# A change to a kernel

A Trainium2 kernel in Tile for eight cores. Each change is traced through the code before it is run; then its result is given, and at the end why.

## The inputs

From the reference program:

~~~python
kernel_name = 'mk_cond_seq_d2_seqx_r2_972a48'
~~~

The reference program's inputs, by name, type and shape, before any split over the cores:

~~~text
x: bfloat16 [8, 512, 512]
cond_256: bfloat16 [8, 128]
L0_cond_attn_gamma_w: bfloat16 [512, 128]
L0_cond_attn_beta_w: bfloat16 [512, 128]
L0_cond_W_q: bfloat16 [512, 512]
L0_cond_W_k: bfloat16 [512, 512]
L0_cond_W_v: bfloat16 [512, 512]
L0_cond_W_o: bfloat16 [512, 512]
L0_cond_attn_alpha_w: bfloat16 [512, 128]
L0_cond_ffn_gamma_w: bfloat16 [512, 128]
L0_cond_ffn_beta_w: bfloat16 [512, 128]
L0_cond_gate_w: bfloat16 [2048, 512]
L0_cond_hidden_w: bfloat16 [2048, 512]
L0_cond_out_w: bfloat16 [512, 2048]
L0_cond_out_b: bfloat16 [512]
L0_cond_ffn_alpha_w: bfloat16 [512, 128]
L1_cond_norm_w: bfloat16 [512, 128]
L1_cond_up_w: bfloat16 [4096, 512]
L1_cond_down_w: bfloat16 [512, 2048]
~~~

## The kernel

This version passes the check below. Lines that stand in the diff are not repeated here, as marked.

~~~python
from concourse import mybir
import concourse.bass as bass
from concourse.masks import make_identity
AF = mybir.ActivationFunctionType
ALU = mybir.AluOpType
AX = mybir.AxisListType
ET = mybir.EngineType
BF = mybir.dt.bfloat16
F16 = mybir.dt.float16
F32 = mybir.dt.float32
def input_shard_spec():
    return {
        "x": (("core_a", "core_b", "hbm"), None, None),
        "cond_256": (("core_a", "core_b", "hbm"), None),
    }
def kernel(tc, ins, outs):
    nc = tc.nc
    P = 128
    SC = float((16 / 512) ** 0.5)
    x = ins["x"]
    cond = ins["cond_256"]
    out = outs[0]
    from contextlib import ExitStack
    with ExitStack() as es:
# ... lines 25 to 44 stand in the diff
        load_mod("L0_cond_attn_beta_w")
# ... lines 46 to 52 stand in the diff
        outT = wp.tile([P, 16, 512], BF, name="w_out")
        dnT = wp.tile([P, 16, 512], BF, name="w_dn")
# ... lines 55 to 62 stand in the diff
            return f
        def thunk_cols(dst, key, c0, n):
# ... lines 65 to 99 stand in the diff
                nc.vector.tensor_scalar(out=cv[:, 16:20], in0=pc[:, 0:4], scalar1=1.0, scalar2=None, op0=ALU.add)
            else:
# ... lines 102 to 302 stand in the diff
            for t in range(4):
                cc.remote_dma_broadcast_einops(every[t], mine[:, t, :], remote_sem=sems[t], repeat="R p f -> S p R f")
            for t in range(4):
                cc.wait_inc(sems[t], 16, acquire=[every[t]])
        for t in range(4):
            nc.sync.dma_start(out=out[:, t * 128:(t + 1) * 128, :].rearrange("r p d -> p r d"), in_=every[t])
~~~

## The check

Each version is built for the chip and then run in the instruction-level simulator with its race detector on. The run must end, and the outputs must be finite and agree with the reference within bounds. A version can fail by a data race, a semaphore race, a deadlock, NaN or inf, wrong values, a read of memory that it has not written, or a refusal by the build. The simulator fills memory that was never written with NaN and refuses most reads of bytes that still belong to an earlier tile. Tile gives a tile its slot at its first write; tiles of one tag take their slots in the order in which the code first writes them, while other ready work may be reordered; a deadlock over slots is found when the kernel is built. The race detector takes semaphore waits and drains, with what follows from them, as order. Queue order serves between TensorE's matmuls and transposes, except in the row-tile case below; on another engine it does not order a compute instruction's write after an earlier compute instruction's read, whatever the distance. It also counts as data races, when nothing orders them, two engines on one PSUM bank and 32-partition quadrant, reads included; two matmuls from different row tiles of one tiling mode into one bank and quadrant; and two Pool instructions in which different Q7 cores both read or both write the same 16 partitions, the cores being counted from each operand's start partition. A wait on an engine's compute instruction covers its earlier compute instructions. Most reads of SBUF or PSUM bytes last written under another tensor's name are refused, padding included.

## Change 1, to the kernel above

~~~diff
--- before.py
+++ after.py
@@ -25,20 +25,20 @@
         wp = es.enter_context(tc.sbuf_pool(name="wp", bufs=1))
         sp = es.enter_context(tc.sbuf_pool(name="sp", bufs=1))
         rp = es.enter_context(tc.sbuf_pool(name="rp", bufs=2))
-        pp = es.enter_context(tc.sbuf_pool(name="pp", bufs=3))
-        ps_s = es.enter_context(tc.psum_pool(name="ps_s", bufs=3))
+        pp = es.enter_context(tc.sbuf_pool(name="pp", bufs=4))
+        ps_s = es.enter_context(tc.psum_pool(name="ps_s", bufs=2))
         ps_o = es.enter_context(tc.psum_pool(name="ps_o", bufs=1))
         ps_t = es.enter_context(tc.psum_pool(name="ps_t", bufs=1))
-        ps_m = es.enter_context(tc.psum_pool(name="ps_m", bufs=3))
-        es.enter_context(tc.manual_schedule(engines={ET.SP}))
+        ps_m = es.enter_context(tc.psum_pool(name="ps_m", bufs=2))
+        es.enter_context(tc.manual_schedule())
         xs = sp.tile([P, 4, 512], BF, name="xs")
         tT = sp.tile([P, 1], BF, name="tT")
-        nc.scalar.dma_start(out=xs[:], in_=x[0].rearrange("(t p) d -> p t d", p=P))
         nc.scalar.dma_start(out=tT[:], in_=cond.rearrange("b c -> c b"))
+        nc.sync.dma_start(out=xs[:], in_=x[0].rearrange("(t p) d -> p t d", p=P))
         outb = sp.tile([P, 512], BF, name="outb")
         modw = {}
         def load_mod(key):
-            t = sp.tile([P, 512], BF, tag="modw", bufs=4, name="mw_" + key)
+            t = sp.tile([P, 512], BF, tag="mw" + ("C" if "attn_alpha" in key else "A" if "gamma" in key or "alpha" in key else "B"), name="mw_" + key)
             nc.sync.dma_start_transpose(out=t[:].rearrange("p (a r) -> p a r", a=1), in_=ins[key][:, :])
             modw[key] = t
         load_mod("L0_cond_attn_gamma_w")
@@ -46,7 +46,8 @@
         def wtile(key, rows):
             return wp.tile([P, 4, rows], BF, name="w_" + key)
         wA = wp.tile([P, 4, 4, 512], BF, tag="wA", name="wA")
-        WqT, WkT, WvT, WoT = (wA[:, i] for i in range(4))
+        WoT = wp.tile([P, 4, 512], BF, name="w_o")
+        WqT, WkT, WvT = (wA[:, i] for i in range(3))
         gT = wtile("gate", 2048)
         hT_w = wtile("hid", 2048)
         upT = wtile("up", 4096)
@@ -55,8 +56,6 @@
         nc.sync.dma_start_transpose(out=WqT, in_=ins["L0_cond_W_q"][:, :])
         nc.sync.dma_start_transpose(out=WkT, in_=ins["L0_cond_W_k"][:, :])
         nc.sync.dma_start_transpose(out=WvT, in_=ins["L0_cond_W_v"][:, :])
-        nc.sync.dma_start_transpose(out=WoT, in_=ins["L0_cond_W_o"][:, :])
-        load_mod("L0_cond_attn_alpha_w")
         def thunk_rows(dst, key, r0, n):
             def f():
                 nc.sync.dma_start_transpose(out=dst[:, :, r0:r0 + n], in_=ins[key][r0:r0 + n, :])
@@ -65,35 +64,44 @@
             def f():
                 nc.sync.dma_start_transpose(out=dst[:, c0:c0 + n, :], in_=ins[key][:, c0 * 128:(c0 + n) * 128])
             return f
-        queue = []
-        queue.append(lambda: [load_mod(k) for k in ("L0_cond_ffn_gamma_w", "L0_cond_ffn_beta_w", "L0_cond_ffn_alpha_w", "L1_cond_norm_w")])
+        def mods(*keys):
+            return lambda: [load_mod(k) for k in keys]
+        load = {}
+        def when(n, *fs):
+            load.setdefault(n, []).extend(fs)
+        G = lambda r, n: thunk_rows(gT, "L0_cond_gate_w", r, n)
+        H = lambda r, n: thunk_rows(hT_w, "L0_cond_hidden_w", r, n)
+        U = lambda r, n: thunk_rows(upT, "L1_cond_up_w", r, n)
+        when(-1, mods("L0_cond_attn_alpha_w"), lambda: nc.sync.dma_start_transpose(out=WoT[:], in_=ins["L0_cond_W_o"][:, :]), G(0, 512))
+        when(3, mods("L0_cond_ffn_gamma_w", "L0_cond_ffn_beta_w"))
+        when(5, H(0, 512))
+        when(9, G(512, 512))
+        when(13, H(512, 512))
+        when(17, G(1024, 512))
+        when(19, H(1024, 512))
+        when(21, G(1536, 512))
+        when(23, H(1536, 512))
+        when(31, mods("L0_cond_ffn_alpha_w", "L1_cond_norm_w"), thunk_cols(outT, "L0_cond_out_w", 0, 8), thunk_cols(outT, "L0_cond_out_w", 8, 8))
+        when(32, thunk_cols(dnT, "L1_cond_down_w", 0, 8), thunk_cols(dnT, "L1_cond_down_w", 8, 8))
         for i in range(4):
-            queue.append(thunk_rows(gT, "L0_cond_gate_w", i * 512, 512))
-            queue.append(thunk_rows(hT_w, "L0_cond_hidden_w", i * 512, 512))
-        for i in range(4):
-            queue.append(thunk_cols(outT, "L0_cond_out_w", i * 4, 4))
-        for i in range(8):
-            queue.append(thunk_rows(upT, "L1_cond_up_w", (i // 2) * 512 + (i % 2) * 2048, 512))
-        for i in range(4):
-            queue.append(thunk_cols(dnT, "L1_cond_down_w", i * 4, 4))
-        def pop(n):
-            for _ in range(n):
-                if queue:
-                    queue.pop(0)()
+            when(33, U(2048 + i * 512, 512), U(i * 512, 512))
+        mhalf = sp.tile([P, 4], F32, name="mhalf")
+        nc.gpsimd.memset(mhalf[:], -0.5)
         ident = sp.tile([P, P], F16, name="ident")
         make_identity(nc, ident[:])
-        mhalf = sp.tile([P, 4], F32, name="mhalf")
-        nc.gpsimd.memset(mhalf[:], -0.5)
         ones_f = sp.tile([P, P], F32, name="ones_f")
         nc.gpsimd.memset(ones_f[:], 1.0)
         m1536 = sp.tile([P, 1], F32, name="m1536")
         nc.gpsimd.memset(m1536[:], -1536.0)
         trep = sp.tile([P, P], BF, name="trep")
-        nc.vector.tensor_scalar(out=trep[:], in0=ones_f[:], scalar1=tT[:, 0:1], scalar2=None, op0=ALU.mult)
         nc.gpsimd.dma_start(out=outb[:], in_=ins["L0_cond_out_b"].rearrange("(a d) -> a d", a=1).broadcast_to([P, 512]))
+        def mm_tile(name):
+            return ps_m.tile([P, 512], F32, tag="mm", name=name)
+        def pair_tile(name):
+            return ps_s.tile([P, 2, 512], F32, tag="s", name=name)
         cv = sp.tile([P, 20], F32, name="cv")
         def modvec(i, key):
-            pc = ps_m.tile([P, 512], F32, tag="mm", name="pc")
+            pc = mm_tile("pc")
             for c in range(4):
                 nc.tensor.matmul(pc[:, c:c + 1], lhsT=modw[key][:, c * 128:(c + 1) * 128], rhs=tT[:, 0:1], start=True, stop=True)
             if i == 4:
@@ -102,201 +110,370 @@
                 nc.vector.tensor_copy(cv[:, 4 * i:4 * i + 4], pc[:, 0:4])
         def alphavec(key, name):
             a = sp.tile([P, 512], F32, name=name)
-            pc = ps_m.tile([P, 512], F32, tag="mm", name="pca")
+            pc = mm_tile("pca")
             nc.tensor.matmul(pc[:], lhsT=trep[:], rhs=modw[key][:], start=True, stop=True)
-            nc.scalar.copy(a[:], pc[:])
+            nc.vector.tensor_copy(a[:], pc[:])
             return a
-        def rstd_of(src, name):
+        h1T = sp.tile([P, 4, 512], F16, tag="hT", name="h1T")
+        xn0 = sp.tile([P, 4, 512], F16, tag="V", name="xn0")
+        ss0 = sp.tile([P, 8], F32, name="ss0")
+        for t in range(4):
             junk = rp.tile([P, 512], BF, tag="junk", name="junk")
-            ss = rp.tile([P, 2], F32, tag="ss", bufs=4, name="ss")
-            nc.scalar.activation(out=junk[:], in_=src, func=AF.Square, accum_out=ss[:, 0:1])
-            nc.gpsimd.tensor_scalar(out=ss[:, 1:2], in0=ss[:, 0:1], scalar1=1.0 / 512, scalar2=1e-6, op0=ALU.mult, op1=ALU.add)
-            rs = rp.tile([P, 1], F32, tag="rs", bufs=4, name="rs")
-            nc.gpsimd.tensor_tensor(out=rs[:], in0=ss[:, 1:2], in1=mhalf[:, 0:1], op=ALU.pow)
-            return rs
-        def norm_T(src_of, tiles, dst, col0, gcol, bcol):
-            n = len(tiles)
-            for i, t in enumerate(tiles):
-                rs = rstd_of(src_of(t), "n")
-                xn = rp.tile([P, 512], F16, tag="xn", name="xn")
-                nc.vector.tensor_scalar(out=xn[:], in0=src_of(t), scalar1=rs[:, 0:1], scalar2=None, op0=ALU.mult)
-                pt = ps_t.tile([P, 4, 128], F16, tag="pt", name="pt")
-                for c in range(4):
-                    nc.tensor.transpose(out=pt[:, c, :], in_=xn[:, c * 128:(c + 1) * 128], identity=ident[:])
-                for c in range(4):
-                    o = dst[:, c, col0 + i * 128:col0 + (i + 1) * 128]
-                    if bcol is None:
-                        nc.scalar.activation(out=o, in_=pt[:, c, :], func=AF.Copy, scale=cv[:, gcol + c:gcol + c + 1])
-                    else:
-                        nc.scalar.activation(out=o, in_=pt[:, c, :], func=AF.Identity, scale=cv[:, gcol + c:gcol + c + 1], bias=cv[:, bcol + c:bcol + c + 1])
+            if t % 2 == 0:
+                nc.scalar.activation(out=junk[:], in_=xs[:, t, :], func=AF.Square, accum_out=ss0[:, t:t + 1])
+            else:
+                nc.vector.tensor_tensor_reduce(out=junk[:], in0=xs[:, t, :], in1=xs[:, t, :], scale=1.0, scalar=0.0, op0=ALU.mult, op1=ALU.add, accum_out=ss0[:, t:t + 1])
+        nc.gpsimd.tensor_scalar(out=ss0[:, 4:8], in0=ss0[:, 0:4], scalar1=1.0 / 512, scalar2=1e-6, op0=ALU.mult, op1=ALU.add)
+        rs0 = sp.tile([P, 4], F32, name="rs0")
+        nc.gpsimd.tensor_tensor(out=rs0[:], in0=ss0[:, 4:8], in1=mhalf[:], op=ALU.pow)
+        nc.vector.tensor_scalar(out=trep[:], in0=ones_f[:], scalar1=tT[:, 0:1], scalar2=None, op0=ALU.mult)
         modvec(0, "L0_cond_attn_gamma_w")
         modvec(1, "L0_cond_attn_beta_w")
-        h1T = sp.tile([P, 4, 512], F16, tag="hT", name="h1T")
-        norm_T(lambda t: xs[:, t, :], range(4), h1T, 0, 0, 4)
+        for t in range(4):
+            if t == 3:
+                nc.scalar.activation(out=xn0[:, t, :], in_=xs[:, t, :], func=AF.Copy, scale=rs0[:, t:t + 1])
+            else:
+                nc.vector.tensor_scalar(out=xn0[:, t, :], in0=xs[:, t, :], scalar1=rs0[:, t:t + 1], scalar2=None, op0=ALU.mult)
+        for c2 in range(2):
+            ptp = pair_tile("pt0")
+            for c in (2 * c2, 2 * c2 + 1):
+                pt = ptp[:, c % 2, :].bitcast(F16)
+                for t in range(4):
+                    nc.tensor.transpose(out=pt[:, t * 128:(t + 1) * 128], in_=xn0[:, t, c * 128:(c + 1) * 128], identity=ident[:])
+                src = pt[:, 0:512]
+                if c % 2 == 0:
+                    nc.scalar.activation(out=h1T[:, c, :], in_=src, func=AF.Identity, scale=cv[:, c:c + 1], bias=cv[:, 4 + c:5 + c])
+                else:
+                    nc.vector.tensor_scalar(out=h1T[:, c, :], in0=src, scalar1=cv[:, c:c + 1], scalar2=cv[:, 4 + c:5 + c], op0=ALU.mult, op1=ALU.add)
+        for f in load[-1]:
+            f()
+        tab = {}
+        def at(n, kind, fn):
+            tab.setdefault((n, kind), []).append(fn)
         QT = sp.tile([P, 4, 512], F16, name="QT")
         KT = sp.tile([P, 4, 512], F16, name="KT")
         V = sp.tile([P, 4, 512], F16, tag="V", name="V")
-        def proj_q(g):
-            p = ps_m.tile([P, 512], F32, tag="mm", name="pq")
-            for c in range(4):
-                nc.tensor.matmul(p[:], lhsT=WqT[:, c, g * 128:(g + 1) * 128], rhs=h1T[:, c, :], start=c == 0, stop=c == 3)
-            nc.scalar.activation(out=QT[:, g, :], in_=p[:], func=AF.Copy, scale=SC)
-        def proj_k(g):
-            p = ps_m.tile([P, 512], F32, tag="mm", name="pk")
-            for c in range(4):
-                nc.tensor.matmul(p[:], lhsT=WkT[:, c, g * 128:(g + 1) * 128], rhs=h1T[:, c, :], start=c == 0, stop=c == 3)
-            nc.scalar.copy(KT[:, g, :], p[:])
-        def proj_v(t):
-            p = ps_m.tile([P, 512], F32, tag="mm", name="pv")
-            for c in range(4):
-                nc.tensor.matmul(p[:], lhsT=h1T[:, c, t * 128:(t + 1) * 128], rhs=WvT[:, c, :], start=c == 0, stop=c == 3)
-            nc.vector.tensor_copy(V[:, t, :], p[:])
+        st = {}
+        def proj(n, kind, g, evac):
+            def pe():
+                p = st[kind, g] = mm_tile("p" + kind)
+                for c in range(4):
+                    if kind == "v":
+                        nc.tensor.matmul(p[:], lhsT=h1T[:, c, g * 128:(g + 1) * 128], rhs=WvT[:, c, :], start=c == 0, stop=c == 3)
+                    else:
+                        W = WqT if kind == "q" else WkT
+                        nc.tensor.matmul(p[:], lhsT=W[:, c, g * 128:(g + 1) * 128], rhs=h1T[:, c, :], start=c == 0, stop=c == 3)
+            def ev():
+                p = st.pop((kind, g))
+                if kind == "q":
+                    nc.scalar.activation(out=QT[:, g, :], in_=p[:], func=AF.Copy, scale=SC)
+                else:
+                    d = KT if kind == "k" else V
+                    (nc.scalar.copy if evac == "act" else nc.vector.tensor_copy)(d[:, g, :], p[:])
+            if n is None:
+                pe()
+                ev()
+            else:
+                at(n, "pe", pe)
+                at(n + 1, "act" if kind == "q" else evac, ev)
+        proj(None, "q", 0, "act")
+        proj(None, "k", 0, "dve")
+        proj(0, "q", 1, "act")
+        proj(0, "k", 1, "dve")
+        proj(1, "v", 0, "dve")
+        proj(2, "q", 2, "act")
+        proj(2, "k", 2, "dve")
+        proj(3, "v", 1, "dve")
+        proj(4, "q", 3, "act")
+        proj(4, "k", 3, "dve")
+        proj(5, "v", 2, "dve")
+        proj(6, "v", 3, "dve")
         x1 = sp.tile([P, 4, 512], F32, name="x1")
         x2 = x1
         h2T = sp.tile([P, 4, 512], F16, name="h2T")
-        woF = sp.tile([P, 4, 512], F16, name="woF")
-        def attn_group(qt, g, rsum):
-            nm = rp.tile([P, 4], F32, tag="nm", bufs=4, name="nm")
-            pr = pp.tile([P, 4, 512], F16, tag="pr", name="pr")
-            for j in range(4):
-                s = ps_s.tile([P, 512], F32, tag="s", name="s")
-                nc.tensor.matmul(s[:], lhsT=QT[32 * j:32 * j + 32, g, qt * 128:(qt + 1) * 128], rhs=KT[32 * j:32 * j + 32, g, :], start=True, stop=True)
-                nc.vector.tensor_reduce(out=nm[:, j:j + 1], in_=s[:], axis=AX.X, op=ALU.max, negate=True)
-                nc.scalar.activation(out=pr[:, j, :], in_=s[:], func=AF.Exp, bias=nm[:, j:j + 1], scale=1.0, accum_out=rsum[:, 4 * g + j:4 * g + j + 1])
-            pT = pp.tile([P, 16, 128], F16, tag="pT", name="pT")
-            nc.sync.dma_start_transpose(out=pT[:], in_=pr[:].rearrange("p a b -> p (a b)"))
-            return pT
-        def av_group(po, g, pT):
-            for j in range(4):
-                h = 4 * g + j
-                for kt in range(4):
-                    nc.tensor.matmul(po[:, h * 32:(h + 1) * 32], lhsT=pT[:, j * 4 + kt, :], rhs=V[:, kt, h * 32:(h + 1) * 32], start=kt == 0, stop=kt == 3)
-        def attn_finish(qt, po, rsum):
-            rec = rp.tile([P, 16], F32, tag="rec", name="rec")
-            nc.vector.reciprocal(rec[:], rsum[:])
-            o = rp.tile([P, 512], F16, tag="xn", name="osb")
-            nc.vector.tensor_tensor(out=o[:].rearrange("p (h d) -> p h d", h=16), in0=po[:].rearrange("p (h d) -> p h d", h=16),
-                                    in1=rec[:].rearrange("p (h a) -> p h a", a=1).broadcast_to([P, 16, 32]), op=ALU.mult)
-            pt = ps_t.tile([P, 4, 128], F16, tag="pt", name="pto")
-            for c in range(4):
-                nc.tensor.transpose(out=pt[:, c, :], in_=o[:, c * 128:(c + 1) * 128], identity=ident[:])
-            oT = rp.tile([P, 4, 128], F16, tag="oT", name="oT")
-            nc.scalar.copy(oT[:], pt[:])
-            py = ps_m.tile([P, 512], F32, tag="mm", name="py")
-            for c in range(4):
-                nc.tensor.matmul(py[:], lhsT=oT[:, c, :], rhs=woF[:, c, :], start=c == 0, stop=c == 3)
-            nc.vector.tensor_tensor(out=x1[:, qt, :], in0=py[:], in1=xs[:, qt, :], op=ALU.add)
-        for g in range(4):
-            proj_q(g)
-            proj_k(g)
-        for t in range(4):
-            proj_v(t)
-        pop(1)
-        for qt in range(4):
-            rsum = rp.tile([P, 16], F32, tag="rsum", name="rsum")
-            po = ps_o.tile([P, 512], F32, tag="po", name="po")
-            for g in range(4):
-                pT = attn_group(qt, g, rsum)
-                av_group(po, g, pT)
-                pop(1 if qt < 3 else 2)
-            if qt == 0:
-                a_bc = alphavec("L0_cond_attn_alpha_w", "a_bc")
+        h3T = sp.tile([P, 4, 512], F16, tag="hT", name="h3T")
+        bc = {}
+        fb = sp.tile([P, 512], F32, name="fb")
+        at(8, "pe", lambda: bc.update(a=alphavec("L0_cond_attn_alpha_w", "a_bc")))
+        def ffmods():
+            modvec(2, "L0_cond_ffn_gamma_w")
+            modvec(3, "L0_cond_ffn_beta_w")
+        at(13, "pe", ffmods)
+        def late_mods():
+            bc.update(f=alphavec("L0_cond_ffn_alpha_w", "f_bc"))
+            modvec(4, "L1_cond_norm_w")
+            nc.gpsimd.tensor_tensor(out=fb[:], in0=outb[:], in1=bc["f"][:], op=ALU.mult)
+            nc.gpsimd.tensor_scalar(out=bc["f"][:], in0=bc["f"][:], scalar1=0.5, scalar2=None, op0=ALU.mult)
+        at(45, "pe", late_mods)
+        def add_fb(t):
+            return lambda: nc.gpsimd.tensor_tensor(out=x1[:, t, :], in0=x1[:, t, :], in1=fb[:], op=ALU.add)
+        for t in range(4):
+            at(46 + t, "dve", add_fb(t))
+        rsums = {}
+        pos = {}
+        pTs = {}
+        prs = {}
+        def s_pair(n):
+            i, half = n // 2, n % 2
+            qt, g = i // 4, i % 4
+            if half == 0:
+                prs[i] = pp.tile([P, 4, 512], F16, tag="pr", bufs=3, name="pr")
+            if i % 4 == 0 and half == 0:
+                rsums[qt] = rp.tile([P, 16], F32, tag="rsum", name="rsum")
+            s = pair_tile("s")
+            nm = rp.tile([P, 2], F32, tag="nm", bufs=4, name="nm")
+            for jj in range(2):
+                j = 2 * half + jj
+                nc.tensor.matmul(s[:, jj, :], lhsT=QT[32 * j:32 * j + 32, g, qt * 128:(qt + 1) * 128], rhs=KT[32 * j:32 * j + 32, g, :], start=True, stop=True)
+            nc.vector.tensor_reduce(out=nm[:], in_=s[:], axis=AX.X, op=ALU.max, negate=True)
+            return s, nm
+        def exp_pair(n, s, nm):
+            i, half = n // 2, n % 2
+            qt, g = i // 4, i % 4
+            for jj in range(2):
+                j = 2 * half + jj
+                nc.scalar.activation(out=prs[i][:, j, :], in_=s[:, jj, :], func=AF.Exp, bias=nm[:, jj:jj + 1], scale=1.0, accum_out=rsums[qt][:, 4 * g + j:4 * g + j + 1])
+            if half == 1:
+                pTs[i] = pp.tile([P, 16, 128], F16, tag="pT", bufs=4, name="pT")
+                nc.sync.dma_start_transpose(out=pTs[i][:], in_=prs.pop(i)[:].rearrange("p a b -> p (a b)"))
+        def av_group(i):
+            def f():
+                qt, g = i // 4, i % 4
+                if g == 0:
+                    pos[qt] = ps_o.tile([P, 512], F32, tag="po", name="po")
+                po, pT = pos[qt], pTs.pop(i)
+                for j in range(4):
+                    h = 4 * g + j
+                    for kt in range(4):
+                        nc.tensor.matmul(po[:, h * 32:(h + 1) * 32], lhsT=pT[:, j * 4 + kt, :], rhs=V[:, kt, h * 32:(h + 1) * 32], start=kt == 0, stop=kt == 3)
+            return f
+        for i in range(16):
+            at({0: 7, 1: 7, 2: 8}.get(i, 2 * i + 4), "pe", av_group(i))
+        def norm_chain(n, t, dst, gcol, bcol):
+            d = {}
+            def sq():
+                junk = rp.tile([P, 512], BF, tag="junk", name="junk")
+                ss = rp.tile([P, 2], F32, tag="ss", bufs=4, name="ss")
+                nc.scalar.activation(out=junk[:], in_=x1[:, t, :], func=AF.Square, accum_out=ss[:, 0:1])
+                nc.gpsimd.tensor_scalar(out=ss[:, 1:2], in0=ss[:, 0:1], scalar1=1.0 / 512, scalar2=1e-6, op0=ALU.mult, op1=ALU.add)
+                rs = d["rs"] = rp.tile([P, 1], F32, tag="rs", bufs=4, name="rs")
+                nc.gpsimd.tensor_tensor(out=rs[:], in0=ss[:, 1:2], in1=mhalf[:, 0:1], op=ALU.pow)
+            def xn():
+                x = d["xn"] = rp.tile([P, 512], F16, tag="xn", name="xn")
+                nc.vector.tensor_scalar(out=x[:], in0=x1[:, t, :], scalar1=d["rs"][:, 0:1], scalar2=None, op0=ALU.mult)
+            def tr():
+                pt = d["pt"] = ps_t.tile([P, 8, 128], F16, tag="pt", name="pt")
                 for c in range(4):
-                    nc.gpsimd.tensor_tensor(out=woF[:, c, :], in0=WoT[:, c, :], in1=a_bc[:], op=ALU.mult)
-                f_bc = alphavec("L0_cond_ffn_alpha_w", "f_bc")
-                modvec(2, "L0_cond_ffn_gamma_w")
-                modvec(3, "L0_cond_ffn_beta_w")
-                modvec(4, "L1_cond_norm_w")
-            attn_finish(qt, po, rsum)
-            norm_T(lambda t: x1[:, t, :], [qt], h2T, qt * 128, 8, 12)
-        pop(100)
-        fb = sp.tile([P, 512], F32, name="fb")
-        nc.gpsimd.tensor_tensor(out=fb[:], in0=outb[:], in1=f_bc[:], op=ALU.mult)
-        for c in range(16):
-            nc.gpsimd.tensor_tensor(out=outT[:, c, :].bitcast(F16), in0=outT[:, c, :], in1=f_bc[:], op=ALU.mult)
-        gtall = wp.tile([P, 2, 16, 256], BF, tag="wA", name="gtall")
-        def ffn(half):
-            t0 = half * 256
-            gt = gtall[:, half]
-            for fc in range(8):
-                pg = ps_m.tile([P, 2, 256], F32, tag="mm", name="pg")
-                ph = ps_m.tile([P, 2, 256], F32, tag="mm", name="ph")
-                for k in range(2):
-                    f = (fc * 2 + k) * 128
-                    for c in range(4):
-                        nc.tensor.matmul(pg[:, k, :], lhsT=gT[:, c, f:f + 128], rhs=h2T[:, c, t0:t0 + 256], start=c == 0, stop=c == 3)
-                sil = rp.tile([P, 2, 256], F32, tag="sil", name="sil")
-                nc.scalar.activation(out=sil[:], in_=pg[:], func=AF.Silu)
-                for k in range(2):
-                    f = (fc * 2 + k) * 128
-                    for c in range(4):
-                        nc.tensor.matmul(ph[:, k, :], lhsT=hT_w[:, c, f:f + 128], rhs=h2T[:, c, t0:t0 + 256], start=c == 0, stop=c == 3)
-                nc.vector.tensor_tensor(out=gt[:, fc * 2:fc * 2 + 2, :], in0=ph[:], in1=sil[:], op=ALU.mult)
-            for i in range(2):
-                t = half * 2 + i
-                xb = rp.tile([P, 512], F32, tag="xb", name="xb")
-                nc.gpsimd.tensor_tensor(out=xb[:], in0=x1[:, t, :], in1=fb[:], op=ALU.add)
-                py = ps_m.tile([P, 512], F32, tag="mm", name="pf")
+                    nc.tensor.transpose(out=pt[:, c, :], in_=d["xn"][:, c * 128:(c + 1) * 128], identity=ident[:])
+            def raw():
+                raw = rp.tile([P, 4, 128], F16, tag="raw", name="raw")
+                nc.scalar.copy(raw[:], d["pt"][:, 0:4, :])
+                for c in range(4):
+                    o = dst[:, c, t * 128:(t + 1) * 128]
+                    if bcol is None:
+                        nc.gpsimd.tensor_scalar(out=o, in0=raw[:, c, :], scalar1=cv[:, gcol + c:gcol + c + 1], scalar2=None, op0=ALU.mult)
+                    else:
+                        nc.gpsimd.tensor_scalar(out=o, in0=raw[:, c, :], scalar1=cv[:, gcol + c:gcol + c + 1], scalar2=cv[:, bcol + c:bcol + c + 1], op0=ALU.mult, op1=ALU.add)
+            at(n, "act", sq)
+            at(n + 1, "dve", xn)
+            at(n + 2, "pe", tr)
+            at(n + 3, "act", raw)
+        def attn_finish(qt, n):
+            d = {}
+            def nrm():
+                rec = rp.tile([P, 16], F32, tag="rec", name="rec")
+                nc.vector.reciprocal(rec[:], rsums[qt][:])
+                o = d["o"] = rp.tile([P, 512], F16, tag="xn", name="osb")
+                nc.vector.tensor_tensor(out=o[:].rearrange("p (h d) -> p h d", h=16), in0=pos[qt][:].rearrange("p (h d) -> p h d", h=16),
+                                        in1=rec[:].rearrange("p (h a) -> p h a", a=1).broadcast_to([P, 16, 32]), op=ALU.mult)
+            def tr():
+                pt = d["pt"] = ps_t.tile([P, 8, 128], F16, tag="pt", name="pto")
+                for c in range(4):
+                    nc.tensor.transpose(out=pt[:, c, :], in_=d["o"][:, c * 128:(c + 1) * 128], identity=ident[:])
+            def cp():
+                oT = d["oT"] = rp.tile([P, 4, 128], F16, tag="oT", name="oT")
+                nc.scalar.copy(oT[:], d["pt"][:, 0:4, :])
+            def op():
+                py = d["py"] = ps_t.tile([P, 512], F32, tag="pt", name="py")
+                for c in range(4):
+                    nc.tensor.matmul(py[:], lhsT=d["oT"][:, c, :], rhs=WoT[:, c, :], start=c == 0, stop=c == 3)
+            def res():
+                tmp = rp.tile([P, 512], F32, tag="tmp", name="tmp")
+                nc.vector.tensor_tensor(out=tmp[:], in0=d["py"][:], in1=bc["a"][:], op=ALU.mult)
+                nc.gpsimd.tensor_tensor(out=x1[:, qt, :], in0=tmp[:], in1=xs[:, qt, :], op=ALU.add)
+            at(n + 1, "dve", nrm)
+            at(n + 2, "pe", tr)
+            at(n + 3, "act", cp)
+            at(n + 3, "pe", op)
+            at(n + 4, "dve", res)
+            norm_chain(n + 5, qt, h2T, 8, 12)
+        gtall = wp.tile([P, 4, 16, 128], BF, name="gtall", tag="wA")
+        def ffn_chunk(t, fc, n, n2):
+            t0 = t * 128
+            d = {}
+            def mm(key, W):
+                def f():
+                    p = d[key] = mm_tile(key).rearrange("p (a b) -> p a b", a=4) if False else ps_m.tile([P, 4, 128], F32, tag="mm", name=key)
+                    for k in range(4):
+                        r = (fc * 4 + k) * 128
+                        for c in range(4):
+                            nc.tensor.matmul(p[:, k, :], lhsT=W[:, c, r:r + 128], rhs=h2T[:, c, t0:t0 + 128], start=c == 0, stop=c == 3)
+                return f
+            def tanh():
+                th = d["th"] = rp.tile([P, 4, 128], F32, tag="sil", name="th")
+                nc.scalar.activation(out=th[:], in_=d["pg"][:], func=AF.Tanh, scale=0.5)
+            def u():
+                nc.vector.scalar_tensor_tensor(out=d["th"][:], in0=d["th"][:], scalar=1.0, in1=d["pg"][:], op0=ALU.add, op1=ALU.mult)
+            def g():
+                nc.vector.tensor_tensor(out=gtall[:, t, 4 * fc:4 * fc + 4, :], in0=d["ph"][:], in1=d["th"][:], op=ALU.mult)
+            at(n, "pe", mm("pg", gT))
+            at(n + 1, "act", tanh)
+            at(n + 1, "dve2", u)
+            at(n2, "pe", mm("ph", hT_w))
+            at(n2 + 1, "dve", g)
+        def ffn_out(t, n):
+            d = {}
+            def mm(f0):
+                def f():
+                    if f0 == 0:
+                        d["py"] = mm_tile("pyo")
+                    for f in range(f0, f0 + 8):
+                        nc.tensor.matmul(d["py"][:], lhsT=gtall[:, t, f, :], rhs=outT[:, f, :], start=f == 0, stop=f == 15)
+                return f
+            def res():
+                tmp = rp.tile([P, 512], F32, tag="tmp", name="tmpo")
+                nc.vector.tensor_tensor(out=tmp[:], in0=d["py"][:], in1=bc["f"][:], op=ALU.mult)
+                nc.gpsimd.tensor_tensor(out=x2[:, t, :], in0=tmp[:], in1=x1[:, t, :], op=ALU.add)
+            at(n, "pe", mm(0))
+            at(n + 1, "pe", mm(8))
+            at(n + 2, "dve", res)
+            norm_chain(n + 3, t, h3T, 16, None)
+        for t in range(4):
+            attn_finish(t, 8 * t + 10)
+            for fc in range(4):
+                ffn_chunk(t, fc, 8 * t + 19 + 2 * fc, 8 * t + 20 + 2 * fc)
+        OUT0 = 51
+        for t in range(4):
+            ffn_out(t, OUT0 + 2 * t)
+        ab = sp.tile([P, 8], F32, name="ab")
+        asum = sp.tile([P, 1], F32, name="asum")
+        wm = sp.tile([P, 1], F32, name="wm")
+        ws = sp.tile([P, 1], F32, name="ws")
+        def wq_abs(i):
+            def f():
+                jb = rp.tile([P, 1024], BF, tag="wa", bufs=1, name="jb")
+                nc.scalar.activation(out=jb[:], in_=dnT[:, 2 * i:2 * i + 2, :].rearrange("p a b -> p (a b)"), func=AF.Abs, accum_out=ab[:, i:i + 1])
+            return f
+        def wq_scale():
+            nc.vector.tensor_reduce(out=asum[:], in_=ab[:], axis=AX.X, op=ALU.add)
+            pws = mm_tile("pws")
+            nc.tensor.matmul(pws[:, 0:1], lhsT=ones_f[:], rhs=asum[:], start=True, stop=True)
+            nc.vector.tensor_scalar(out=wm[:], in0=pws[:, 0:1], scalar1=1.0 / (512 * 2048), scalar2=1e-5, op0=ALU.mult, op1=ALU.max)
+            nc.vector.reciprocal(ws[:], wm[:])
+        def wq_round(i):
+            def f():
+                wa = rp.tile([P, 1024], F16, tag="wa", bufs=1, name="wa")
+                src = dnT[:, 2 * i:2 * i + 2, :].rearrange("p a b -> p (a b)")
+                nc.vector.tensor_scalar(out=wa[:], in0=src, scalar1=ws[:, 0:1], scalar2=1536.0, op0=ALU.mult, op1=ALU.add)
+                nc.vector.tensor_scalar(out=wa[:], in0=wa[:], scalar1=1535.0, scalar2=1537.0, op0=ALU.max, op1=ALU.min)
+                nc.vector.tensor_scalar(out=src, in0=wa[:], scalar1=-1536.0, scalar2=None, op0=ALU.add)
+            return f
+        for i in range(8):
+            at(44 + i, "act", wq_abs(i))
+            at(54 + i, "dve2", wq_round(i))
+        at(53, "dve2", wq_scale)
+        mine = sp.tile([P, 4, 512], BF, tag="V", name="mine")
+        L1S = OUT0 + 8
+        def l1(t):
+            b = L1S + 4 * t
+            d = {}
+            def up(s):
+                def f():
+                    if s == 0:
+                        d["hb"] = pp.tile([P, 2048], BF, tag="pr", bufs=3, name="hb")
+                        d["am"] = rp.tile([P, 4], F32, tag="am", name="am")
+                        d["am4"] = rp.tile([P, 4], F32, tag="am4", name="am4")
+                    p = d["p", s] = pair_tile("pgl")
+                    for half, off in ((0, 2048), (1, 0)):
+                        for c in range(4):
+                            nc.tensor.matmul(p[:, half, :], lhsT=h3T[:, c, t * 128:(t + 1) * 128], rhs=upT[:, c, off + s * 512:off + (s + 1) * 512], start=c == 0, stop=c == 3)
+                return f
+            def gelu(s):
+                def f():
+                    ge = d["ge"] = rp.tile([P, 512], F32, tag="sil", name="ge")
+                    nc.scalar.activation(out=ge[:], in_=d["p", s][:, 0, :], func=AF.Gelu)
+                return f
+            def mul(s):
+                def f():
+                    hb, am4 = d["hb"], d["am4"]
+                    nc.vector.tensor_tensor(out=hb[:, s * 512:(s + 1) * 512], in0=d["p", s][:, 1, :], in1=d["ge"][:], op=ALU.mult)
+                    nc.vector.tensor_reduce(out=am4[:, s:s + 1], in_=hb[:, s * 512:(s + 1) * 512], axis=AX.X, op=ALU.max, apply_absolute_value=True)
+                return f
+            def quant():
+                am, am4, hb = d["am"], d["am4"], d["hb"]
+                nc.vector.tensor_reduce(out=am[:, 0:1], in_=am4[:], axis=AX.X, op=ALU.max)
+                nc.vector.tensor_scalar(out=am[:, 1:2], in0=am[:, 0:1], scalar1=1e-5, scalar2=1.0 / 127, op0=ALU.max, op1=ALU.mult)
+                nc.vector.reciprocal(am[:, 2:3], am[:, 1:2])
+                nc.vector.tensor_tensor(out=am[:, 3:4], in0=am[:, 1:2], in1=wm[:], op=ALU.mult)
+                hq = d["hq"] = hb[:].bitcast(F16)
+                nc.vector.tensor_scalar(out=hq, in0=hb[:], scalar1=am[:, 2:3], scalar2=1536.0, op0=ALU.mult, op1=ALU.add)
+                d["hqT"] = pp.tile([P, 16, 128], BF, tag="pT", bufs=4, name="hqT")
+            def tq(q):
+                def f():
+                    pt = d["pt", q] = (ps_t if q == 0 else ps_o).tile([P, 8, 128], F16, tag="pt" if q == 0 else "po", name="ptq")
+                    for k in range(8):
+                        nc.tensor.transpose(out=pt[:, k, :], in_=d["hq"][:, (8 * q + k) * 128:(8 * q + k + 1) * 128], identity=ident[:])
+                return f
+            def ev(q, eng):
+                def f():
+                    o, i = d["hqT"][:, 8 * q:8 * q + 8, :], d["pt", q][:]
+                    if eng == "act":
+                        nc.scalar.activation(out=o, in_=i, func=AF.Identity, bias=m1536[:, 0:1], scale=1.0)
+                    else:
+                        nc.vector.tensor_scalar(out=o, in0=i, scalar1=-1536.0, scalar2=None, op0=ALU.add)
+                return f
+            def down():
+                py = d["py"] = mm_tile("pd")
                 for f in range(16):
-                    nc.tensor.matmul(py[:], lhsT=gt[:, f, i * 128:(i + 1) * 128], rhs=outT[:, f, :].bitcast(F16), start=f == 0, stop=f == 15)
-                nc.vector.tensor_tensor(out=x2[:, t, :], in0=py[:], in1=xb[:], op=ALU.add)
-        ffn(0)
-        ffn(1)
-        ab = sp.tile([P, 8], F32, name="ab")
-        for i in range(8):
-            jb = rp.tile([P, 1024], BF, tag="jb", bufs=1, name="jb")
-            nc.scalar.activation(out=jb[:], in_=dnT[:, 2 * i:2 * i + 2, :].rearrange("p a b -> p (a b)"), func=AF.Abs, accum_out=ab[:, i:i + 1])
-        asum = sp.tile([P, 1], F32, name="asum")
-        nc.vector.tensor_reduce(out=asum[:], in_=ab[:], axis=AX.X, op=ALU.add)
-        pws = ps_m.tile([P, 512], F32, tag="mm", name="pws")
-        nc.tensor.matmul(pws[:, 0:1], lhsT=ones_f[:], rhs=asum[:], start=True, stop=True)
-        wm = sp.tile([P, 1], F32, name="wm")
-        nc.vector.tensor_scalar(out=wm[:], in0=pws[:, 0:1], scalar1=1.0 / (512 * 2048), scalar2=1e-5, op0=ALU.mult, op1=ALU.max)
-        ws = sp.tile([P, 1], F32, name="ws")
-        nc.vector.reciprocal(ws[:], wm[:])
-        for i in range(8):
-            wa = rp.tile([P, 1024], F16, tag="wa", bufs=1, name="wa")
-            src = dnT[:, 2 * i:2 * i + 2, :].rearrange("p a b -> p (a b)")
-            dst = src
-            nc.gpsimd.tensor_scalar(out=wa[:], in0=src, scalar1=ws[:, 0:1], scalar2=1536.0, op0=ALU.mult, op1=ALU.add)
-            nc.gpsimd.tensor_scalar(out=wa[:], in0=wa[:], scalar1=1535.0, scalar2=1537.0, op0=ALU.max, op1=ALU.min)
-            nc.gpsimd.tensor_scalar(out=dst, in0=wa[:], scalar1=-1536.0, scalar2=None, op0=ALU.add)
-        h3T = sp.tile([P, 4, 512], F16, tag="hT", name="h3T")
-        mine = sp.tile([P, 4, 512], BF, tag="V", name="mine")
-        def l1(t):
-            norm_T(lambda tt: x2[:, tt, :], [t], h3T, t * 128, 16, None)
-            hb = pp.tile([P, 2048], BF, tag="pr", name="hb")
-            am = rp.tile([P, 4], F32, tag="am", name="am")
-            am4 = rp.tile([P, 4], F32, tag="am4", name="am4")
+                    nc.tensor.matmul(py[:], lhsT=d["hqT"][:, f, :], rhs=dnT[:, f, :], start=f == 0, stop=f == 15)
+            def fin():
+                nc.vector.scalar_tensor_tensor(out=mine[:, t, :], in0=d["py"][:], scalar=d["am"][:, 3:4], in1=x2[:, t, :], op0=ALU.mult, op1=ALU.add)
             for s in range(4):
-                pg = ps_m.tile([P, 512], F32, tag="mm", name="pgl")
-                for c in range(4):
-                    nc.tensor.matmul(pg[:], lhsT=h3T[:, c, t * 128:(t + 1) * 128], rhs=upT[:, c, 2048 + s * 512:2048 + (s + 1) * 512], start=c == 0, stop=c == 3)
-                ge = rp.tile([P, 512], F32, tag="sil", name="ge")
-                nc.scalar.activation(out=ge[:], in_=pg[:], func=AF.Gelu)
-                pv = ps_m.tile([P, 512], F32, tag="mm", name="pvl")
-                for c in range(4):
-                    nc.tensor.matmul(pv[:], lhsT=h3T[:, c, t * 128:(t + 1) * 128], rhs=upT[:, c, s * 512:(s + 1) * 512], start=c == 0, stop=c == 3)
-                nc.vector.tensor_tensor(out=hb[:, s * 512:(s + 1) * 512], in0=pv[:], in1=ge[:], op=ALU.mult)
-                nc.vector.tensor_reduce(out=am4[:, s:s + 1], in_=hb[:, s * 512:(s + 1) * 512], axis=AX.X, op=ALU.max, apply_absolute_value=True)
-            nc.vector.tensor_reduce(out=am[:, 0:1], in_=am4[:], axis=AX.X, op=ALU.max)
-            nc.vector.tensor_scalar(out=am[:, 1:2], in0=am[:, 0:1], scalar1=1e-5, scalar2=1.0 / 127, op0=ALU.max, op1=ALU.mult)
-            nc.vector.reciprocal(am[:, 2:3], am[:, 1:2])
-            nc.vector.tensor_tensor(out=am[:, 3:4], in0=am[:, 1:2], in1=wm[:], op=ALU.mult)
-            hq = hb[:].bitcast(F16)
-            nc.vector.tensor_scalar(out=hq, in0=hb[:], scalar1=am[:, 2:3], scalar2=1536.0, op0=ALU.mult, op1=ALU.add)
-            hqT = pp.tile([P, 16, 128], BF, tag="pT", name="hqT")
-            for q in range(4):
-                pt = ps_t.tile([P, 4, 128], F16, tag="pt", name="ptq")
-                for k in range(4):
-                    nc.tensor.transpose(out=pt[:, k, :], in_=hq[:, (4 * q + k) * 128:(4 * q + k + 1) * 128], identity=ident[:])
-                nc.scalar.activation(out=hqT[:, 4 * q:4 * q + 4, :], in_=pt[:], func=AF.Identity, bias=m1536[:, 0:1], scale=1.0)
-            py = ps_m.tile([P, 512], F32, tag="mm", name="pd")
-            for f in range(16):
-                nc.tensor.matmul(py[:], lhsT=hqT[:, f, :], rhs=dnT[:, f, :], start=f == 0, stop=f == 15)
-            nc.vector.scalar_tensor_tensor(out=mine[:, t, :], in0=py[:], scalar=am[:, 3:4], in1=x2[:, t, :], op0=ALU.mult, op1=ALU.add)
+                at(b + s, "pe", up(s))
+                at(b + s + 1, "act", gelu(s))
+                at(b + s + 1, "dve2", mul(s))
+            at(b + 4, "dve2", quant)
+            if t < 3:
+                at(b + 5, "pe", tq(0))
+                at(b + 6, "act", ev(0, "act"))
+                at(b + 6, "pe", tq(1))
+                at(b + 7, "act", ev(1, "act"))
+                at(b + 7, "pe", down)
+                at(b + 8, "dve", fin)
+            else:
+                at(b + 5, "pe", tq(0))
+                at(b + 5, "pe", tq(1))
+                at(b + 6, "act", ev(0, "act"))
+                at(b + 6, "dve", ev(1, "dve"))
+                at(b + 6, "pe", down)
+                at(b + 7, "dve", fin)
         for t in range(4):
             l1(t)
+        def run(n, kind):
+            for f in tab.pop((n, kind), ()):
+                f()
+        for n in range(L1S + 24):
+            if n < 32:
+                s, nm = s_pair(n)
+            run(n, "dve")
+            run(n, "act")
+            run(n, "dve2")
+            if n < 32:
+                exp_pair(n, s, nm)
+            for f in load.pop(n, ()):
+                f()
+            run(n, "pe")
+        assert len(tab) == 0, list(tab)
         every = [(gT if t < 2 else hT_w)[:, 2 * (t % 2):2 * (t % 2) + 2, :].rearrange("p a (b d) -> p (a b) d", d=512) for t in range(4)]
         with tc.collective(replica_groups=[list(range(8))], shared_outs=every, sems=4) as cc:
             sems = cc.sems
~~~

### Trace

1. Hunks in order.
   - Pools: `pp` 4; `ps_s` 2 (tiles now two banks wide), `ps_m` 2. `manual_schedule()` covers every engine. `xs` loads on SP. Tags `mwA/B/C` replace `modw`.
   - `WoT` becomes its own tile; wA slice 3 is unused.
   - The `when` table replaces the `pop` queue.
   - Layer 0 norm: `ss0`, `rs0`, `xn0` (tag `V`), transposes through `pair_tile`.
   - Everything else becomes `at(n, kind, fn)` entries, run per step as: s_pair, dve, act, dve2, exp_pair, loads, pe.
   - `woF` goes; alpha multiplies after PSUM. Silu becomes tanh with a halved `f_bc`. Weight rounding moves to DVE. `tq` uses `ps_t` and `ps_o`.

2. PSUM count: `ps_s` 2 slots x [2,512] F32 = 4 banks, `ps_o` 1, `ps_t` 1, `ps_m` 2. The total is 8 of 8, so it fits.

3. SBUF bytes per partition.
   - wp: 16384 (wA/gtall) + 4096 + 16384 + 16384 + 32768 + 16384 + 16384 = 118784.
   - sp: six 4 KiB tiles (xs, hT, V, QT, KT, h2T) 24576; x1 8192; fb, a_bc, f_bc 6144; outb 1024; mw 3072; ident, ones, trep 1024; small about 384. Sum 44416.
   - rp: junk, xn, raw, oT 8192; sil 4096; tmp 4096; wa 2048; small tiles about 768. Sum 19200.
   - pp: pr 3 x 4096 + pT 4 x 4096 = 28672.
   - Total 211072. The Trainium skill's SBUF page leaves about 208 KiB = 212992 after the descriptor scratch. About 1.9 KiB remain.

4. Can `mm` (2 slots) deadlock under program order? A slot is safe if the readers of the tile two back are emitted before the new write.
   - Start: q0, k0 are evacuated at once. n=0 opens q1, k1; n=1 evacuates both before opening v0; n=2 evacuates v0 then opens q2, k2; v3 opens at 6 and is evacuated at 7.
   - Step 8 alphavec and step 13 modvecs evacuate inside themselves.
   - FFN: pg at 19, `tanh` and `u` at 20, then ph; `g` at 21 dve, then the next pg. The last pg is at 49, ph at 50, g at 51.
   - Step 45: ph(44) is drained in dve, then `late_mods`, registered first, then pg.
   - pyo at 51+2t, drained at 53+2t. `pws` at 53 dve2 follows the drain. pd at 66, 70, 74, 77, each drained one step later.
   At most two are live, and each drain precedes.

5. `pt` has one slot. Attention t, with n=8t+10: tr n+2, cp n+3 (act), op n+3 (pe, later in the step), res n+4, norm tr n+7, raw n+8; the next begins at n+10. FFN norm: tr 56+2t, raw 57+2t, so the last raw is at 63. `tq(0)` is at 64, 68, 72, 76, with ev one step later. No overlap.
   `po`: av(4t+3) at 8t+10, nrm at 8t+11, next av at 8t+12. The last nrm is at 35 and `tq(1)` first at 65.

6. `s` pairs: reduce and exp of step n are both emitted in step n, so slots free. Two row tiles of one pair go to separate banks (`s[:, jj, :]`). Even n always uses j=0,1 and odd n j=2,3. With two `pt0` tiles taken first, the slot parity holds, and reuse waits on readers anyway. `pgl` opens one per step from 59, gelu and mul reading bank 0 and bank 1 separately one step later.

7. Do reads precede their loads in emission order?
   - QT/KT group 1 evacuated at 1, used at 2; group 2 at 3, used at 4; group 3 at 5, used at 6. V3 lands in dve of 7, av 0 runs in pe of 7.
   - pT: transpose of group i at 2i+1, av at 2i+4 (group 0 and 1 at 7, 2 at 8). pT 4 at step 9 reuses pT 0, read at 7; pT 7 at 15 reuses pT 3, read at 10.
   - H(0) loaded at 5, used at 20; H(1536) at 23, used at 26; outT 31 versus 51; dnT 32 versus 44; upT 33 versus 59, with U covering 0..4095.
   - mw: attn_gamma A, attn_beta B, attn_alpha C; ffn_gamma A, ffn_beta B at 3 after modvec 0, 1; ffn_alpha A, norm B at 31 after step 13. No slot cycle.

8. Shared tags. xn0, V, mine: xn0 is read by transposes before V is written at 2; V is last read at 34 and mine written from 67. wA is last read at 6, gtall first written at 21. `hT`: h1T last read at 6, h3T first written at 57. jb and wa share one slot: abs at 44..51, rounds at 54..61, down from 66. wm and ws are set at 53.
   Suppose alphavec's tile took its tag from the variable `a`: a_bc is last read at 38 and f_bc first written at 45, so even then it is safe.

9. Values. silu(g) = 0.5·g·(1+tanh(g/2)): `u` gives (th+1)·pg, and `f_bc` is halved after `fb` took the full value, so both agree. `add_fb` runs at 46+t, after x1[t]'s last norm read (xn t=3 at 40) and before res at 53. Alpha per output column commutes with Wo, so py·a equals woF. nrm's rsum slot: qt+2 first written at 8qt+16, qt read at 8qt+11.

10. Legality. `u` has one PSUM input; `g` one. GpSimd operands (raw, tmp, x1, fb, xs, cv) are all SBUF. PSUM writes come only from TensorE, with F16 transposes of F16 inputs in even runs, as the PSUM page requires. `tensor_tensor_reduce` accumulates into F32 `ss0`, columns disjoint from those GpSimd writes. `bitcast(F16)` of a bank doubles the last dimension; only written bytes 0:512 are read. `quant` rewrites hb in place at identical bytes of equal width. Vector operands all start at partition 0.

11. Is any step never run? The largest key is 71+7=78, below 83, so the assert holds. (b+4) `mul(3)` is registered before `quant`. am: t+2 is first written at b+12, fin t at b+8.

12. The collective is unchanged; its transposes are done by step 33 and their data consumed before `mine` is complete. How it places instructions under full manual scheduling is not shown.

13. Forecast: no fault found. The riskiest new access is the single-slot `pt`, with py opened in the same step as cp; it is closed by `run(n, "act")` preceding `run(n, "pe")`. The remaining doubts are the 1.9 KiB of space and `tensor_tensor_reduce`. A pass is expected.

Verdict before the run: it passes the check (chance of passing: 80 in 100).

### Result

The version passed the check.

## Why change 1 passed

A near version deadlocked:

~~~text
concourse.bass_interp.DeadlockException: Deadlock detected!
Tile gtall_228 (needed by I-736, InstTensorTensor from kernel.py::327) is waiting for a slot of tag 'wA' of pool 'wp' (bufs=1); all of that tag's slots are held by wA_129.
Tile ph_796 (needed by I-797, InstMatmult from kernel.py::319) is waiting for a slot of tag 'mm' of pool 'ps_m' (bufs=2); all of that tag's slots are held by pg_744, ph_709.
If the tiles on a line above must be live at the same time, raise bufs= for their tag or give some of them another tag.
Core 0, ins I-771, InstTensorReduce from kernel.py::227 deadlocked waiting for instruction I-736, InstTensorTensor from kernel.py::327 to start in instruction I-771
[cut]
~~~

From that version to this one:

~~~diff
--- before.py
+++ after.py
@@ -39,5 +39,5 @@
         modw = {}
         def load_mod(key):
-            t = sp.tile([P, 512], BF, name="mw_" + key)
+            t = sp.tile([P, 512], BF, tag="mw" + ("C" if "attn_alpha" in key else "A" if "gamma" in key or "alpha" in key else "B"), name="mw_" + key)
             nc.sync.dma_start_transpose(out=t[:].rearrange("p (a r) -> p a r", a=1), in_=ins[key][:, :])
             modw[key] = t
@@ -47,5 +47,6 @@
             return wp.tile([P, 4, rows], BF, name="w_" + key)
         wA = wp.tile([P, 4, 4, 512], BF, tag="wA", name="wA")
-        WqT, WkT, WvT, WoT = (wA[:, i] for i in range(4))
+        WoT = wp.tile([P, 4, 512], BF, name="w_o")
+        WqT, WkT, WvT = (wA[:, i] for i in range(3))
         gT = wtile("gate", 2048)
         hT_w = wtile("hid", 2048)
@@ -72,5 +73,5 @@
         H = lambda r, n: thunk_rows(hT_w, "L0_cond_hidden_w", r, n)
         U = lambda r, n: thunk_rows(upT, "L1_cond_up_w", r, n)
-        when(-1, mods("L0_cond_attn_alpha_w"), lambda: nc.sync.dma_start_transpose(out=WoT, in_=ins["L0_cond_W_o"][:, :]), G(0, 512))
+        when(-1, mods("L0_cond_attn_alpha_w"), lambda: nc.sync.dma_start_transpose(out=WoT[:], in_=ins["L0_cond_W_o"][:, :]), G(0, 512))
         when(3, mods("L0_cond_ffn_gamma_w", "L0_cond_ffn_beta_w"))
         when(5, H(0, 512))
~~~

The easiest place to break is the reuse of tag `wA` (`wp`, `bufs=1`). `gtall` can take the slot only after the last reader of `wA`. Its first writer is `g` of `ffn_chunk(0, 0, 19, 20)`, at step 21.

The near version had `WqT, WkT, WvT, WoT = (wA[:, i] for i in range(4))`, and `op` reads `WoT` at steps 13, 21, 29 and 37. Three of those reads are emitted after `g`. The message shows it: gtall_228, needed by I-736, waits on wA_129. I-771, an InstTensorReduce, waits for I-736 to start. The step-29 `op` needs `nrm` of step 27, which is Vector work behind I-736, so `wA` can never be freed. The `mm` line (ph_796 behind pg_744 and ph_709) is likely a consequence: I-736 is the stuck reader of a `ph`.

`WoT = wp.tile([P, 4, 512], BF, name="w_o")` cuts the cycle. `wA` now holds only q, k and v, last read at step 6. The slot rule comes from the message; the emission order comes from the code.

The new tile costs 4096 bytes. The shared `mw` tags save as much (seven tiles to three). Without them the total would be 215168, above the page's about 208 KiB (not run).

The kernel before the change read `WoT` only to build `woF`, long before `gtall`.

The trace in hindsight. The forecast was right. Step 8 decided it: "wA is last read at 6, gtall first written at 21". Recounted, both hold: `proj(6, "v", 3, "dve")` and `at(n2 + 1, "dve", g)` with `n2` = 20. One figure is false: step 10 says that only bytes 0:512 of the bitcast bank are read, but `src = pt[:, 0:512]` is 512 F16 elements, bytes 0:1024. The four transposes write all of them, so its conclusion stands. 

The trace saw `WoT` leave `wA` in step 1, but did not say that the `op` reads up to step 37 made the move necessary. Step 13 ranked the single-slot `pt` as riskiest, while the run nearby broke at `wA`.

The pass settles the two doubts of step 13 for the build and simulator: the space, with about 1,800 bytes spare (211072 recounts), and `tensor_tensor_reduce`. Step 12 rested on unseen builder behaviour for the collective; the result settles that there too. Nothing here was shown on a chip.

To carry over. When a change delays a reader of a tile whose single-slot tag a later tile reuses, under a manual schedule, list every reader of every slice of the old tile and check that each is emitted before the new tile's first write. Then add up the bytes of any tile split off to satisfy that.
